# A change to a kernel

A Trainium2 kernel in raw Bass. Each change is traced through the code before it is run; then its result is given, and at the end why.

## The inputs

From the reference program:

~~~python
kernel_name = 'mk_seq_preln_d2_jaxref_r8_5d52ce'
~~~

The reference program's inputs, by name, type and shape:

~~~text
L0_attn_x: float32 [2, 512, 512]
L0_attn_wq: float32 [512, 512]
L0_attn_bq: float32 [512]
L0_attn_wk: float32 [512, 128]
L0_attn_bk: float32 [128]
L0_attn_wv: float32 [512, 128]
L0_attn_bv: float32 [128]
L0_ffn_w1: float32 [1376, 512]
L0_ffn_w2: float32 [1376, 512]
L0_ffn_w3: float32 [512, 1376]
L1_attn_W_in: float32 [2048, 512]
L1_attn_conv_w: float32 [1024, 4]
L1_attn_conv_b: float32 [1024]
L1_attn_Wx: float32 [64, 1024]
L1_attn_dt_ln_w: float32 [32]
L1_attn_b_ln_w: float32 [16]
L1_attn_c_ln_w: float32 [16]
L1_attn_Wdt: float32 [1024, 32]
L1_attn_dt_bias: float32 [1024]
L1_attn_A: float32 [1024, 16]
L1_attn_D_param: float32 [1024]
L1_attn_W_out: float32 [512, 1024]
L1_ffn_base_w: float32 [512, 512]
L1_ffn_base_b: float32 [512]
L1_ffn_A: float32 [64, 512]
L1_ffn_B: float32 [16, 512, 64]
L1_ffn_router_w: float32 [16, 512]
~~~

## The kernel

This version passes the check below. Parts that the changes do not touch are left out, as marked.

~~~python
# ... lines 1 to 3 stand in the diff
from concourse import mybir
F32 = mybir.dt.float32
BF16 = mybir.dt.bfloat16
U32 = mybir.dt.uint32
ALU = mybir.AluOpType
ACT = mybir.ActivationFunctionType
AXX = mybir.AxisListType.X
P = 128
NB, S, E = 2, 512, 512
NT = NB * S // P
TS_ = S // P
EC = E // P
BANK = 512
H, KV, HD = 32, 8, 16
REP = H // KV
GC = (REP + 1) * HD
QK = KV * GC
NG = NB * KV
PARTS = 6
KROWS = PARTS * HD
HF = 1376
# ... lines 25 to 45 stand in the diff
UNITS = DC * NB * NS
NE, RR = 16, 64
LC = RR + NE
NF4 = np.array([-1.0, -0.6961928009986877, -0.5250730514526367, -0.39491748809814453, -0.28444138169288635,
# ... lines 50 to 52 left out
EDGES = (NF4[:-1] + NF4[1:]) * np.float32(0.5)
STEPS = NF4[1:] - NF4[:-1]
# ... lines 55 to 70 left out
SIGNS = sign_args()
CONSTS = {}
def constants():
    at, parts = 0, []
# ... lines 75 to 88 left out
    for part in range(3):
# ... lines 90 to 98 left out
    put("edge_bias", np.tile(np.array([c for _, c in SIGNS], np.float32), (P, 1)))
# ... lines 100 to 104 left out
def build(nc, x, cst, wqkv, bqkv, w1, w2, w3, w_in, conv, wx, lnw, wdt, acol, w_out, base_w, base_b, lora_a, lora_b, out):
    ctx = ExitStack()
    with ctx:
        sem = lambda name: ctx.enter_context(nc.semaphore(name))
        arena = ctx.enter_context(nc.sbuf_tensor("arena", [P, 53200], F32))
        psum = ctx.enter_context(nc.psum_tensor("psum", [P, 8 * BANK], F32))
        def at(off, n, rows=P):
            return arena[0:rows, off:off + n]
        def at16(off, n, rows=P):
            return arena[0:rows, off:off + n // 2].bitcast(BF16)
        def bank(b, n=1, rows=P):
            return psum[0:rows, b * BANK:(b + n) * BANK]
# ... lines 117 to 119 left out
        C = at(8192, NCST)
        const = lambda name, rows=P: C[0:rows, CONSTS[name][0]:CONSTS[name][0] + CONSTS[name][1]]
# ... lines 122 to 129 left out
        R0 = small + 144 + 1024
# ... lines 131 to 151 left out
        TMP = at(o, TS_ * REP * HD).rearrange("p (t j d) -> p t j d", t=TS_, j=REP); o += TS_ * REP * HD
        assert o <= 39460, o
        o = R0
        HT = at(o, NH * NB * S).rearrange("p (h t) -> p h t", h=NH); o += NH * NB * S
# ... lines 156 to 176 stand in the diff
        U = at(R0, DC * NB * S).rearrange("p (c t) -> p c t", c=DC)
        GS = at(R0 + 8192, DC * NB * S).rearrange("p (c t) -> p c t", c=DC)
        CR = at(R0 + 16384, NS * NB * S).rearrange("p (n t) -> p n t", n=NS)
        CV = at(49192, 2 * NB * S).rearrange("p (k t) -> p k t", k=2)
# ... lines 181 to 189 left out
        PN = at(o + 3072, NB * S, SP_)
        WB = at16(o + 4096, 3 * NB * S, SP_).rearrange("p (k t) -> p k t", k=3)
# ... lines 192 to 198 left out
        SPL = at(o + 1024, 2 * S).rearrange("p (k t) -> p k t", k=2)
# ... lines 200 to 209 left out
        BB = at(o, E); o += E
        LG = at(o, NT * LC).rearrange("p (i n) -> p i n", i=NT); o += NT * LC
        PB = at(o, NT * NE).rearrange("p (i n) -> p i n", i=NT); o += NT * NE
        OH1 = at(o, NT * NE).rearrange("p (i n) -> p i n", i=NT); o += NT * NE
        OH2 = at(o, NT * NE).rearrange("p (i n) -> p i n", i=NT); o += NT * NE
# ... lines 215 to 221 stand in the diff
        ZT = at(o, 2 * NE * RR).rearrange("p (k c n) -> p k c n", k=2, c=8); o += 2 * NE * RR
        assert o <= R0 + 32768
        ld_x = [sem("ld_x0"), sem("ld_x1")]
        ld_const, ld_qkv, ld_w3, ld_wi, ld_scan, ld_wo, ld_moe = (
            sem(n) for n in ("ld_const", "ld_qkv", "ld_w3", "ld_wi", "ld_scan", "ld_wo", "ld_moe"))
        ld_w12 = [sem("ld_w12_%d" % k) for k in range(4)]
        init_done = sem("init_done")
        ln_var, ln_rstd, ln_xn, ln_tr, ln_ev = (sem(n) for n in ("ln_var", "ln_rstd", "ln_xn", "ln_tr", "ln_ev"))
        qkv_done, rope_read, rope_done, v_done = (sem(n) for n in ("qkv_done", "rope_read", "rope_done", "v_done"))
        sk_ready, sk_tr, qt_ev = (sem(n) for n in ("sk_ready", "sk_tr", "qt_ev"))
        max_ps, max_read, ms_ready, mt_tr, mt_ev, ld_rows = (
# ... lines 233 to 240 stand in the diff
            sem(n) for n in ("u_ps", "conv_done", "u_done", "g_ps", "gs_done", "ssm_ps", "ss_ev", "sq_done",
                             "ms_ps", "rr_done", "pn_done"))
        pick_done, bs_done, c_ps, c_ev_act, c_ev_dve = (
            sem(n) for n in ("pick_done", "bs_done", "c_ps", "c_ev_act", "c_ev_dve"))
        dt_ps, sp_done, mx_done, d_done, du_done = (sem(n) for n in ("dt_ps", "sp_done", "mx_done", "d_done", "du_done"))
        b_ps, da_done, dbu_done, scan_done, g_done, ysum, y_read, y_done = (
            sem(n) for n in ("b_ps", "da_done", "dbu_done", "scan_done", "g_done", "ysum", "y_read", "y_done"))
        abs_done = sem("abs_done")
        wo_ps, x_scan = sem("wo_ps"), sem("x_scan")
        lg_ps, lg_ev, lg_sub, lg_exp, route_done, z_done, z_tr, z_ev, out_ps, out_done, st_out = (
            sem(n) for n in ("lg_ps", "lg_ev", "lg_sub", "lg_exp", "route_done", "z_done", "z_tr", "z_ev", "out_ps",
                             "out_done", "st_out"))
        bias_done = sem("bias_done")
        dve_step, act_step, pool_step = sem("dve_step"), sem("act_step"), sem("pool_step")
# ... lines 255 to 258 left out
            def step(self, ins):
                self.n += 1
                ins.then_inc(self.s, 1)
                return self.n
            def wait(self, n=None):
                self.eng.wait_ge(self.s, self.n if n is None else n)
# ... lines 265 to 280 stand in the diff
            sp.dma_start(C, cst).then_inc(ld_const, 16)
            xv = x.rearrange("(i p) e -> p i e", p=P)
            sp.dma_start(X[:, 0:TS_, :], xv[:, 0:TS_, :]).then_inc(ld_x[0], 16)
            sp.dma_start(WQ, wqkv.rearrange("(c p) n -> p c n", p=P)).then_inc(ld_qkv, 16)
            sp.dma_start(BQ, bqkv.broadcast_to([P, 768])).then_inc(ld_qkv, 16)
            sp.dma_start(X[:, TS_:NT, :], xv[:, TS_:NT, :]).then_inc(ld_x[1], 16)
            def load_w12(h):
                n = ht_rows(h)
                sp.dma_start(WR[0:n, h % RING, 0, :], w1[h * P:h * P + n, :]).then_inc(ld_w12[h % RING], 16)
                sp.dma_start(WR[0:n, h % RING, 1, :], w2[h * P:h * P + n, :]).then_inc(ld_w12[h % RING], 16)
# ... lines 291 to 295 left out
            for g in range(NG):
                sp.wait_ge(mt_ev, g + 1)
                for m in range(2):
                    for j in range(REP):
                        sp.dma_start(QT[KROWS + m:KROWS + m + 1, g % 4, j, :],
                                     MTS[REP * m + j:REP * m + j + 1, g % 2, :]).then_inc(ld_rows, 16)
            for h in range(RING, NH):
# ... lines 303 to 311 stand in the diff
            sp.dma_start(LW, lnw).then_inc(ld_scan, 16)
            sp.dma_start(WD, wdt).then_inc(ld_scan, 16)
            sp.wait_ge(y_done, UNITS // NS // 2)
            sp.dma_start(WO, w_out.rearrange("(c p) n -> p c n", p=P)).then_inc(ld_wo, 16)
            sp.wait_ge(g_done, UNITS)
            sp.dma_start(BF, lora_b.rearrange("(c p) n -> p c n", p=P)).then_inc(ld_moe, 16)
            sp.dma_start(BW, base_w.rearrange("(c p) n -> p c n", p=P)).then_inc(ld_moe, 16)
            sp.dma_start(LA, lora_a.rearrange("(c p) n -> p c n", p=P)).then_inc(ld_moe, 16)
            sp.dma_start(BB, base_b.broadcast_to([P, E])).then_inc(ld_moe, 16)
            ov = out.rearrange("(i p) e -> p i e", p=P)
            for i in range(NT):
                sp.wait_ge(out_done, i + 1)
                sp.dma_start(ov[:, i, :], X[:, i, :]).then_inc(st_out, 16)
            sp.wait_ge(st_out, 16 * NT)
        @block.vector
        def _(dve):
            own = Steps(dve, dve_step)
            def statistics(k, half):
                tiles = range(TS_ * half, TS_ * half + TS_)
                if k == 0:
# ... lines 332 to 338 stand in the diff
                    n = own.step(V.bn_stats(ST6[:, i, :], X[:, i, :]))
                for i in tiles:
                    own.wait(n - TS_ + 1 + i % TS_)
                    m = own.step(V.bn_aggr(MV[:, i, :], ST6[:, i, :]))
                own.wait(m)
                V.tensor_scalar(VARE[:, tiles[0]:tiles[0] + TS_], MV[:, tiles[0]:tiles[0] + TS_, 1], 1e-5, None,
                                ALU.add).then_inc(ln_var, 1)
            def normalise(k, tiles=range(NT)):
                for i in tiles:
# ... lines 348 to 351 left out
                    V.tensor_scalar(XN[:, i % 2, :], X[:, i, :], MV[:, i, 0:1], RSTD[:, i:i + 1],
                                    ALU.subtract, ALU.mult).then_inc(ln_xn, 1)
# ... lines 354 to 384 left out
            def w3_prepare(part):
                blocks = W3F.rearrange("p (n k) -> p n k", k=BLK)
                if part < 2:
                    half = slice(43 * part, 43 * part + 43)
# ... lines 389 to 399 left out
                else:
                    half = slice(43 * (part - 3), 43 * (part - 3) + 43)
                    own.wait()
                    V.tensor_tensor(blocks[:, half], blocks[:, half],
                                    AM3[:, 3, half].unsqueeze(2).broadcast_to([P, 43, BLK]), ALU.mult).then_inc(w3_v, 1)
            def prepare(h):
                n = ht_rows(h)
                am = AM[0:n, h % RING]
                raw = WR[0:n, h % RING].rearrange("p w e -> p (w e)").rearrange("p (b k) -> p b k", k=BLK)
                dve.wait_ge(ld_w12[h % RING], 32 * (h // RING + 1))
                if h >= RING:
                    dve.wait_ge(dq_done, 2 * (h - RING + 1))
                own.step(V.tensor_reduce(am[:, 0, :], raw, AXX, ALU.max, apply_absolute_value=True))
                own.wait()
                own.step(V.tensor_scalar(am[:, 1, :], am[:, 0, :], 0.0, None, ALU.is_equal))
                own.wait()
                own.step(V.tensor_tensor(am[:, 2, :], am[:, 0, :], am[:, 1, :], ALU.add))
                own.wait()
                V.reciprocal(am[:, 3, :], am[:, 2, :]).then_inc(am_done, 1)
            def first_tile():
                dve.wait_ge(am_done, 1)
# ... lines 421 to 427 stand in the diff
                    prepare(0)
                    first_tile()
                if i >= 3:
# ... lines 431 to 444 left out
            def finish(g):
# ... lines 446 to 453 left out
                V.tensor_tensor(TMP, o_ps[:, :, :, 0:HD],
                                REC.unsqueeze(3).broadcast_to([P, TS_, REP, HD]), ALU.mult).then_inc(et_used, 1)
                dve.wait_ge(et_used, g + 1)
                xs = X[:, TS_ * b:TS_ * b + TS_, REP * HD * kv:REP * HD * kv + REP * HD]
                V.tensor_tensor(xs, xs, TMP.rearrange("p t j d -> p t (j d)"), ALU.add).then_inc(x_attn, 1)
            for n in range(-3, NG + 2):
                for t in range(TS_):
# ... lines 461 to 467 left out
                    if n == NG - 1:
                        if t == 0:
                            statistics(1, 0)
                        else:
# ... lines 472 to 537 stand in the diff
                    w = W3G[:, g, h * P:h * P + n].rearrange("p (b k) -> p b k", k=BLK // 2)
# ... lines 539 to 576 stand in the diff
            for c in range(DC):
                dve.wait_ge(u_ps, c + 1)
                if c >= 2:
                    dve.wait_ge(u_done, c - 1)
                ps = bank(0, 2).rearrange("p (b t) -> p b t", b=NB)
# ... lines 582 to 594 left out
            V.tensor_copy(PICK, const("pick", SP_).unsqueeze(2).broadcast_to([SP_, NS, P])).then_inc(pick_done, 1)
# ... lines 596 to 600 left out
            for dst, a in ((CS, 64), (BS, RK)):
                src, hi, mid, res = (t[a:a + NS] for t in (PN, WB[:, 0], WB[:, 1], RES2))
# ... lines 603 to 681 left out
            r8 = lambda q: R8[:, q, :]
            rb = lambda a, n: a.unsqueeze(2).broadcast_to([P, NT, n])
# ... lines 684 to 686 left out
            V.tensor_tensor(PB, LG[:, :, RR:LC], rb(r8(0), NE), ALU.subtract).then_inc(lg_sub, 1)
# ... lines 688 to 701 left out
            own.step(V.tensor_tensor(r8(3), V8[:, :, 0], V8[:, :, 1], ALU.add))
            own.wait()
            own.step(V.tensor_scalar(r8(0), r8(3), 1e-6, None, ALU.add))
            own.wait()
            own.step(V.reciprocal(r8(1), r8(0)))
# ... lines 707 to 719 stand in the diff
            def low_rank(i):
                if i >= 2:
                    dve.wait_ge(z_tr, i - 1)
                V.tensor_tensor(Z[:, i % 2], PB[:, i, :].unsqueeze(2).broadcast_to([P, NE, RR]),
                                LG[:, i, 0:RR].unsqueeze(1).broadcast_to([P, NE, RR]), ALU.mult).then_inc(z_done, 1)
# ... lines 725 to 732 left out
        def _(pool):
            own = Steps(pool, pool_step)
            def rstd(k):
                for half in range(2):
                    pool.wait_ge(ln_var, 2 * k + half + 1)
                    G_.tensor_tensor(RSTD[:, TS_ * half:TS_ * half + TS_], VARE[:, TS_ * half:TS_ * half + TS_],
                                     const("mhalf"), ALU.pow).then_inc(ln_rstd, 1)
            pool.wait_ge(ld_const, 16)
# ... lines 741 to 762 stand in the diff
                sk = SK[:, g % 2]
                q, k = sk[:, :, 0:REP], sk[:, :, REP]
                if part == 0:
# ... lines 766 to 781 left out
                else:
# ... lines 783 to 787 left out
                    G_.tensor_copy(k[:, :, 2, :], LO[:, :, REP]).then_inc(sk_ready, 1)
# ... lines 789 to 798 left out
            for n in range(-3, NG + 1):
                for t in range(TS_):
                    if n + 4 < NG:
                        stack(n + 4, t)
                    sums(early(SLOT(n, t)), early(SLOT(n, t) + 1))
                if 0 <= n + 2 < NG:
# ... lines 805 to 811 stand in the diff
                if k >= 2:
                    pool.wait_ge(dbu_done, NS * (k - 1))
                G_.tensor_tensor(DU[:, k % 2, :], D[:, k % 2, :], U[:, k // NB, k % NB * S:k % NB * S + S], ALU.mult)\
                  .then_inc(du_done, 1)
            def times_gate(k):
                pool.wait_ge(y_read, k + 1)
                g = GS[:, k // NB, k % NB * S:k % NB * S + S]
                G_.tensor_tensor(g, g, YT, ALU.mult).then_inc(y_done, 1)
# ... lines 820 to 822 left out
            for m in range(UNITS):
# ... lines 824 to 831 left out
                G_.tensor_tensor(G[:, m % GN, :], HS[m % 4], CR[:, m % NS, b * S:b * S + S], ALU.mult).then_inc(g_done, 1)
# ... lines 833 to 835 left out
        def _(act):
# ... lines 837 to 849 left out
            def exps(step, q):
# ... lines 851 to 853 left out
                act.wait_ge(st_ps, n + 1)
                A.activation(PR[:, step % 3, 2 * q:2 * q + 2, :],
                             bank(2 + 2 * q, 2).rearrange("p (j t) -> p j t", j=2), ACT.Exp, scale=HD ** -0.5)\
# ... lines 857 to 890 stand in the diff
                        exps(TS_ * n + t, 0)
                    signs(early(SLOT(n, t)), early(SLOT(n, t) + 1))
                    if t == 1 and 0 <= n + 1 < NG:
# ... lines 894 to 900 left out
                    if t == 0:
                        if n >= 1:
                            act.wait_ge(pv_done, TS_ * n)
# ... lines 904 to 936 stand in the diff
                A.activation(U[:, c, :], CV[:, c % 2, :], ACT.Silu).then_inc(u_done, 1)
                act.wait_ge(g_ps, c + 1)
                A.activation(GS[:, c, :], bank(2, 2), ACT.Silu).then_inc(gs_done, 1)
            act.wait_ge(ssm_ps, 1)
            A.activation(SQ, bank(4, 2)[0:SP_], ACT.Square).then_inc(sq_done, 1)
            A.activation(SS, bank(4, 2)[0:SP_], ACT.Copy).then_inc(ss_ev, 1)
# ... lines 943 to 945 left out
            A.activation(RMS, RMS, ACT.Exp, scale=-0.5).then_inc(rr_done, 1)
            def softplus(k, part):
                buf = SPL[:, k % 2, :]
                if part == 0:
# ... lines 950 to 952 left out
                    A.activation(buf, bank(6 + k % 2), ACT.Abs, bias=CP[:, k // NB, 5:6]).then_inc(abs_done, 1)
# ... lines 954 to 992 left out
        def _(pe):
# ... lines 994 to 1014 left out
            used = {"mt": 0, "qt": 0, "et": 0}
# ... lines 1016 to 1019 left out
            def turn_stack(g, r):
# ... lines 1021 to 1023 left out
                dst = bank(7)[0:KROWS].bitcast(BF16)
# ... lines 1025 to 1052 left out
            def values(step):
                g, t = step // TS_, step % TS_
                pe.wait_ge(exp_done, 2 * step + 2)
                if t == 0 and g:
                    pe.wait_ge(os_ev, g)
                for j in range(REP):
                    mm = T.matmul(bank(6)[32 * j:32 * j + 32], V1[:, TS_ * (g // KV) + t, g % KV, :],
                                  PR[:, step % 3, j, :], start=(t == 0), stop=(t == TS_ - 1))
                mm.then_inc(pv_done, 1)
# ... lines 1062 to 1087 left out
            pe.wait_ge(os_ev, NG)
            transpose_ln(1)
            def turn_w12(h):
                n = ht_rows(h)
                for w in range(2):
# ... lines 1093 to 1099 stand in the diff
            def turn_w3(p):
                n = ht_rows(p)
                pe.wait_ge(w3_dq, p + 1)
                if p >= 2:
                    pe.wait_ge(w3_ev, p - 1)
                for j in range(2):
                    for r in range(2):
                        mm = T.transpose(bank(p % 2)[0:n, (2 * j + r) * P:(2 * j + r) * P + P],
                                         W3R[:, j, r, p * P:p * P + n], ident)
                mm.then_inc(w3_tr, 1)
            def out_part(rng, i):
                k, (lo, hi) = NT * rng + i, Y_RANGES[rng]
                pe.wait_ge(ht_done, 2 * hi)
                pe.wait_ge(w3_ev, hi)
                if k == 0:
                    pe.wait_ge(ln_ev, 2 * NT)
                if k >= 2:
                    pe.wait_ge(x_ffn, k - 1)
                for h in range(lo, hi):
                    n = ht_rows(h)
# ... lines 1120 to 1128 stand in the diff
                for b in range(NB):
                    if h:
                        pe.wait_ge(ht_done, 2 * (h - 1) + b + 1)
                    for w in range(2):
                        for c in range(EC):
# ... lines 1134 to 1149 stand in the diff
            def to_ssm(c):
                pe.wait_ge(u_done, c + 1)
                for b in range(NB):
                    mm = T.matmul(bank(4 + b)[0:SP_], WX[:, c, :], U[:, c, b * S:b * S + S], start=(c == 0), stop=(c == DC - 1))
                if c == DC - 1:
                    mm.then_inc(ssm_ps, 1)
            for c in range(DC):
                for half in range(2):
                    if c:
                        pe.wait_ge((conv_done, gs_done)[half], c)
# ... lines 1160 to 1163 left out
                    mm.then_inc((u_ps, g_ps)[half], 1)
# ... lines 1165 to 1289 left out
~~~

## The check

Each version is built for the chip and then run in the instruction-level simulator with its race detector on. The run must end, and the outputs must be finite and agree with the reference within bounds. A version can fail by a data race, a semaphore race, a deadlock, NaN or inf, wrong values, a read of memory that it has not written, or a refusal by the build. The simulator fills memory that was never written with NaN and refuses most reads of bytes that still belong to an earlier tile. The race detector takes semaphore waits and drains, with what follows from them, as order. Queue order serves between TensorE's matmuls and transposes, except in the row-tile case below; on another engine it does not order a compute instruction's write after an earlier compute instruction's read, whatever the distance. It also counts as data races, when nothing orders them, two engines on one PSUM bank and 32-partition quadrant, reads included; two matmuls from different row tiles of one tiling mode into one bank and quadrant; and two Pool instructions in which different Q7 cores both read or both write the same 16 partitions, the cores being counted from each operand's start partition. A wait on an engine's compute instruction covers its earlier compute instructions. Most reads of SBUF or PSUM bytes last written under another tensor's name are refused, padding included.

## Change 1, to the kernel above

~~~diff
--- before.py
+++ after.py
@@ -1,3 +1,4 @@
+import itertools
 from contextlib import ExitStack
 import numpy as np
 import concourse.bass as bass
@@ -25,21 +26,38 @@
 NH = -(-HF // P)
 BLK = 64
 EDGES_N = 15
-W1, W2, W3 = range(3)
-SIGN_TILES = (2, 4, 6, 8, 10)
-PIECES = [(W1, 0), (W2, 0), (W3, 0), (W3, 1), (W3, 2), (W3, 3), (W2, 2), (W3, 4), (W2, 4), (W3, 5), (W2, 6), (W3, 6),
-          (W3, 7), (W2, 8), (W3, 8), (W2, 10), (W3, 9), (W3, 10)]
-SIGN_STEPS = EDGES_N * len(PIECES)
-EARLY_MAX = 82
-by_vector = lambda h: 0 if h == 0 else 1 if h in SIGN_TILES else 2
-W3_AFTER = {0: (0, 1), 1: (2, 3), 3: (4,), 4: (5,), 6: (6,), 8: (7,), 9: (8,), 10: (9, 10)}
-STEPS_BY = [80, 98, 114, 141, 154, 180, 193, 221, 234, 257, 270]
-for h_, by in enumerate(STEPS_BY):
-    assert h_ not in SIGN_TILES or by >= EDGES_N * (PIECES.index((W2, h_)) + 1)
-    assert all(by + 13 >= EDGES_N * (PIECES.index((W3, p)) + 1) for p in W3_AFTER.get(h_, ()))
-Y_RANGES = ((0, 4), (4, 8), (8, NH))
-Y_AFTER = {4: [(0, i) for i in range(0, 4)], 6: [(0, i) for i in range(4, 8)], 8: [(1, i) for i in range(0, 4)]}
-Y_LAST = [(1, i) for i in range(4, 8)]
+W12, W3 = range(2)
+PAIRS = [tuple(range(p, min(p + 2, NH))) for p in range(0, NH, 2)]
+EARLY = [(W12, 0), (W3, 0), (W3, 1)]
+LATE = [(W12, 1), (W12, 2), (W12, 3), (W12, 4), (W3, 2), (W12, 5), (W12, 6), (W12, 7), (W3, 3), (W12, 8), (W12, 9),
+        (W12, 10), (W3, 4), (W3, 5)]
+EARLY_STEPS = EDGES_N * len(EARLY)
+LATE_STEPS = EDGES_N * len(LATE)
+W3_EARLY_AFTER = {0: (0, 1), 1: (2, 3)}
+Y_RANGES = ((0, 4), (4, 8), (8, 10), (10, NH))
+NR = len(Y_RANGES)
+Y_AFTER = {(W3, 2): [(0, i) for i in range(0, 5)], (W12, 5): [(0, 5)], (W12, 6): [(0, 6)], (W12, 7): [(0, 7)],
+           (W3, 3): [(1, i) for i in range(0, 4)], (W12, 8): [(1, 4)], (W12, 9): [(1, 5)], (W12, 10): [(1, 6)],
+           (W3, 4): [(1, 7)] + [(2, i) for i in range(NT)], (W3, 5): [(3, i) for i in range(NT)]}
+def plan():
+    gate_up, turn, part = 6, 2, 3
+    at_, pe = {}, 0
+    for u, unit in enumerate([(W12, 0)] + LATE):
+        m, k = unit
+        pe = max(pe, EDGES_N * u) + turn
+        at_["evac", unit] = pe
+        if m == W12:
+            for b in range(NB):
+                pe += gate_up
+                at_["hidden", k, b] = pe + 1
+            if k in W3_EARLY_AFTER:
+                at_["evac_early", k] = pe + 1
+        for rng, i in Y_AFTER.get(unit, ()):
+            pe += -(-part * (Y_RANGES[rng][1] - Y_RANGES[rng][0]) // 4)
+            at_["out", rng, i] = pe + 1
+    return at_
+AT = plan()
+W3_BEFORE = {h: sum(len(PAIRS[k]) for m, k in LATE[:LATE.index((W12, h))] if m == W3) + 2 * min(h, 2) for h in range(1, NH)}
 DI, NS, RK, KC = 1024, 16, 32, 4
 DC = DI // P
 SP_ = 80
@@ -156,21 +174,22 @@
         DQ3 = at(o, NH * E).rearrange("p (h e) -> p h e", h=NH); o += NH * E
         DQT = at(o, 2 * 2 * E).rearrange("p (k w c h) -> p k w c h", k=2, w=2, c=EC); o += 2 * 2 * E
         SG = at(o, NB * S); o += NB * S
-        NTB = at(o, 2 * 2 * E).rearrange("p (k n) -> p k n", k=2); o += 4 * E
-        NACC = at(o, 2 * E); o += 2 * E
+        NMARK = 4
+        MARK = at(o, NMARK * 2 * E).rearrange("p (k n) -> p k n", k=NMARK); o += NMARK * 2 * E
+        NACC = at(o, 2 * 2 * E).rearrange("p (k n) -> p k n", k=2); o += 4 * E
         DQ = at(o, 2 * 2 * E).rearrange("p (k w e) -> p k w e", k=2, w=2); o += 4 * E
         assert o <= 39460, o
         AM3 = at(39460, 4 * 86).rearrange("p (q n) -> p q n", q=4)
         AMX = at(39804, 172).rearrange("p (g b) -> p g b", g=4)
-        W3A = at(39976, 2 * BANK).rearrange("p (k n) -> p k n", k=2)
+        EACC = [at(39976, 2 * BANK), at(R0 + 11008, 2 * BANK)]
+        EMARK = at(R0, 4 * BANK).rearrange("p (k n) -> p k n", k=2)
         W3F = at(41000, 4 * HF)
         W3R = at(41000, 4 * HF).rearrange("p (j r h) -> p j r h", j=2, r=2)
         W3G = at(41000, 4 * HF).rearrange("p (g h) -> p g h", g=4)
         RING = 4
         WR = at(46504, RING * 2 * E).rearrange("p (k w e) -> p k w e", k=RING, w=2)
         o = 46504 + RING * 2 * E
-        W3M = at(o, 2 * BANK).rearrange("p (k n) -> p k n", k=2); o += 2 * BANK
-        W3T = at(o, 2 * BANK).rearrange("p (k n) -> p k n", k=2); o += 2 * BANK
+        ETERM = at(o, 4 * BANK).rearrange("p (k n) -> p k n", k=2); o += 4 * BANK
         AM = at(o, RING * 4 * 16).rearrange("p (k q n) -> p k q n", k=RING, q=4); o += RING * 64
         assert o <= 53200, o
         WI = at(41000, EC * 2 * DI).rearrange("p (c n) -> p c n", c=EC)
@@ -215,7 +234,7 @@
         V8 = at(o, NT * 8).rearrange("p (i n) -> p i n", i=NT); o += NT * 8
         I8 = at(o, NT * 8).bitcast(U32).rearrange("p (i n) -> p i n", i=NT); o += NT * 8
         IF = at(o, NT * 2).rearrange("p (i n) -> p i n", i=NT); o += NT * 2
-        W12 = at(o, NT * 2).rearrange("p (i n) -> p i n", i=NT); o += NT * 2
+        ROUTE_W = at(o, NT * 2).rearrange("p (i n) -> p i n", i=NT); o += NT * 2
         R8 = at(o, 4 * NT).rearrange("p (q i) -> p q i", q=4); o += 4 * NT
         Z = at(o, 2 * NE * RR).rearrange("p (k e r) -> p k e r", k=2, e=NE)
         ZF = at(o, 2 * NE * RR).rearrange("p (k c n) -> p k c n", k=2, c=8); o += 2 * NE * RR
@@ -233,8 +252,9 @@
             sem(n) for n in ("max_ps", "max_read", "ms_ready", "mt_tr", "mt_ev", "ld_rows"))
         st_ps, exp_done, pv_done, os_ev, et_tr, et_used, x_attn = (
             sem(n) for n in ("st_ps", "exp_done", "pv_done", "os_ev", "et_tr", "et_used", "x_attn"))
-        am_done, w2_v, w3_v, w3_t, w3_add, w3_dq, w3_tr, w3_ev = (
-            sem(n) for n in ("am_done", "w2_v", "w3_v", "w3_t", "w3_add", "w3_dq", "w3_tr", "w3_ev"))
+        am_done, w3_v, e_term, e_add, w3_dq, w3_tr, w3_ev, mark_done = (
+            sem(n) for n in ("am_done", "w3_v", "e_term", "e_add", "w3_dq", "w3_tr", "w3_ev", "mark_done"))
+        mark_used = [sem("mark_used_lo"), sem("mark_used_hi")]
         nf_v, dq_done, dq_tr, dq_ev, gu_ps, silu_done, ht_done, y_ps, x_ffn = (
             sem(n) for n in ("nf_v", "dq_done", "dq_tr", "dq_ev", "gu_ps", "silu_done", "ht_done", "y_ps", "x_ffn"))
         u_ps, conv_done, u_done, g_ps, gs_done, ssm_ps, ss_ev, sq_done, ms_ps, rr_done, pn_done = (
@@ -265,16 +285,24 @@
         block = ctx.enter_context(nc.Block())
         V, A, G_, T = nc.vector, nc.scalar, nc.gpsimd, nc.tensor
         ht_rows = lambda h: min(P, HF - h * P)
-        early = lambda slot: min(slot * 9 // 10 + max(0, slot - 60) * 2 // 10, EARLY_MAX)
+        SLOT = lambda n, t: TS_ * (n + 3) + t
+        early = lambda slot: min(max(0, slot) * EARLY_STEPS // SLOT(NG - 1, 0), EARLY_STEPS)
         adds_after = lambda s: (EDGES_N - 1) * (s // EDGES_N) + s % EDGES_N
-        SLOT = lambda n, t: TS_ * (n + 3) + t
-        def piece(q):
-            m, h = PIECES[q]
-            return W3G[:, :, h * P:h * P + ht_rows(h)] if m == W3 else WR[0:ht_rows(h), h % RING, m, :]
-        def like(buf, q):
-            m, h = PIECES[q]
-            n = ht_rows(h)
-            return buf[:, 0:4 * n].rearrange("p (g h) -> p g h", g=4) if m == W3 else buf[0:n]
+        def codes(unit):
+            m, k = unit
+            if m == W12:
+                return WR[0:ht_rows(k), k % RING]
+            lo = PAIRS[k][0] * P
+            return W3G[:, :, lo:lo + sum(ht_rows(p) for p in PAIRS[k])]
+        def like(buf, unit):
+            m, k = unit
+            if m == W12:
+                return buf[0:ht_rows(k)].rearrange("p (w e) -> p w e", w=2)
+            n = sum(ht_rows(p) for p in PAIRS[k])
+            return buf[:, 0:4 * n].rearrange("p (g h) -> p g h", g=4)
+        def half_of(a, w):
+            n = a.shape[1] // 2
+            return a[:, n * w:n * w + n]
         STEP_SUM = float(np.float32(float(NF4[0]) + float(STEPS.astype(np.float64).sum()) / 2))
         @block.sync
         def _(sp):
@@ -303,9 +331,8 @@
                 sp.wait_ge(dq_done, 2 * (h - RING + 1))
                 load_w12(h)
             sp.wait_ge(dq_done, 2 * NH)
-            sp.wait_ge(w3_add, (EDGES_N - 1) * len(PIECES))
+            sp.wait_ge(w3_tr, NH)
             sp.dma_start(CP, conv.rearrange("(c p) n -> p c n", p=P)).then_inc(ld_scan, 16)
-            sp.wait_ge(w3_tr, NH)
             sp.dma_start(WI, w_in.rearrange("(c p) n -> p c n", p=P)).then_inc(ld_wi, 16)
             sp.dma_start(WX, wx.rearrange("(c p) n -> p c n", p=P)).then_inc(ld_scan, 16)
             sp.dma_start(AC, acol).then_inc(ld_scan, 16)
@@ -332,7 +359,7 @@
                     dve.wait_ge(ld_x[half], 16)
                 else:
                     dve.wait_ge((None, x_attn, x_ffn, x_scan)[k],
-                                (None, KV * (half + 1), 2 * NT + TS_ * (half + 1), TS_ * (half + 1))[k])
+                                (None, KV * (half + 1), (NR - 1) * NT + TS_ * (half + 1), TS_ * (half + 1))[k])
                 if k:
                     dve.wait_ge(ln_xn, NT * k)
                 for i in tiles:
@@ -421,7 +448,7 @@
                 for w in range(2):
                     v = WR[:, 0, w, :].rearrange("p (b k) -> p b k", k=BLK)
                     V.tensor_tensor(v, v, AM[:, 0, 3, w * (E // BLK):(w + 1) * (E // BLK)].unsqueeze(2)
-                                    .broadcast_to([P, E // BLK, BLK]), ALU.mult).then_inc(w2_v, 1)
+                                    .broadcast_to([P, E // BLK, BLK]), ALU.mult).then_inc(nf_v, 1)
             for i in range(NT):
                 rope(i)
                 if i == 1:
@@ -472,66 +499,44 @@
                             prepare(t)
             dve.wait_ge(et_tr, NG)
             dve.wait_ge(pv_done, NG * TS_)
-            def nf4(h):
+            def scaled(h):
                 n = ht_rows(h)
-                ws = by_vector(h)
-                am, wide = AM[0:n, h % RING], ws * E
-                v = WR[0:n, h % RING].rearrange("p w e -> p (w e)")[:, 0:wide]
-                acc = NACC[0:n, 0:wide]
-                b3 = lambda a: a.rearrange("p (b k) -> p b k", k=BLK)
-                rb = lambda a: a.unsqueeze(2).broadcast_to([n, wide // BLK, BLK])
+                b3 = WR[0:n, h % RING].rearrange("p w (b k) -> p (w b) k", k=BLK)
                 dve.wait_ge(am_done, h + 1)
-                if ws == 0:
-                    scale_codes(h)
-                    return
-                V.tensor_tensor(b3(v), b3(v), rb(am[:, 3, 0:wide // BLK]), ALU.mult).then_inc(nf_v, 1)
-                dve.wait_ge(nf_v, h)
-                dve.wait_ge(dq_done, 2 * h)
-                def edge(i):
-                    return own.step(V.tensor_scalar(NTB[0:n, i % 2, 0:wide], v, float(EDGES[i]), float(STEPS[i]),
-                                                    ALU.is_gt, ALU.mult))
-                edge(0)
-                last = edge(1)
-                own.wait(last)
-                added = own.step(V.scalar_tensor_tensor(acc, NTB[0:n, 0, 0:wide], float(NF4[0]), NTB[0:n, 1, 0:wide],
-                                                        ALU.add, ALU.add))
-                own.wait(added)
-                made = edge(2)
-                for i in range(3, EDGES_N + 1):
-                    before = added
-                    if i < EDGES_N:
-                        nxt = edge(i)
-                    own.wait(max(made, before))
-                    added = own.step(V.tensor_tensor(acc, acc, NTB[0:n, (i - 1) % 2, 0:wide], ALU.add))
-                    if i < EDGES_N:
-                        made = nxt
-                        own.wait(added)
-                    if i in (10, 12, 14):
-                        out_add(h - 1, i // 2 - 5)
-                    if i == 6 and h + 3 < NH:
-                        prepare(h + 3)
-                    if i == 12 and ws == 2:
-                        hidden(h - 1, 0)
-                        hidden(h - 1, 1)
-                own.wait(added)
-                scale_codes(h)
-            def scale_codes(h):
-                n, ws, am = ht_rows(h), by_vector(h), AM[0:ht_rows(h), h % RING]
-                b3 = lambda a: a.rearrange("p (b k) -> p b k", k=BLK)
+                V.tensor_tensor(b3, b3, AM[0:n, h % RING, 3].unsqueeze(2).broadcast_to([n, 2 * E // BLK, BLK]), ALU.mult)\
+                 .then_inc(nf_v, 1)
+            def edge(t):
+                u, i = divmod(t, EDGES_N)
+                unit = LATE[u]
+                mark, acc = like(MARK[:, t % NMARK], unit), like(NACC[:, u % 2], unit)
+                dve.wait_ge(mark_done, t + 1)
+                step = float(STEPS[i]) / 2
+                if i == 0 and u >= 2:
+                    if LATE[u - 2][0] == W12:
+                        dve.wait_ge(dq_done, 2 * (LATE[u - 2][1] + 1))
+                    else:
+                        dve.wait_ge(w3_dq, sum(len(PAIRS[k]) for k in range(LATE[u - 2][1] + 1)))
+                for w, used in enumerate(mark_used):
+                    part = half_of(acc, w)
+                    if i == 0:
+                        V.tensor_scalar(part, half_of(mark, w), step, STEP_SUM, ALU.mult, ALU.add).then_inc(used, 1)
+                    else:
+                        dve.wait_ge(used, t)
+                        V.scalar_tensor_tensor(part, half_of(mark, w), step, part, ALU.mult, ALU.add).then_inc(used, 1)
+            def scale_codes(h, acc, fused):
+                n, am = ht_rows(h), AM[0:ht_rows(h), h % RING]
                 for w in range(2):
                     if h >= 2:
                         dve.wait_ge(dq_tr, 2 * (h - 2) + w + 1)
                     dst = DQ[0:n, h % 2, w].rearrange("p (b k) -> p b k", k=BLK)
+                    src = acc[:, w].rearrange("p (b k) -> p b k", k=BLK)
                     scale = am[:, 0, w * (E // BLK):(w + 1) * (E // BLK)].unsqueeze(2).broadcast_to([n, E // BLK, BLK])
-                    if w < ws:
-                        V.tensor_tensor(dst, b3(NACC[0:n, w * E:w * E + E]), scale, ALU.mult).then_inc(dq_done, 1)
+                    if fused:
+                        V.scalar_tensor_tensor(dst, src, STEP_SUM, scale, ALU.add, ALU.mult).then_inc(dq_done, 1)
                     else:
-                        dve.wait_ge(w3_add, (EDGES_N - 1) * (PIECES.index((w, h)) + 1))
-                        V.scalar_tensor_tensor(dst, b3(WR[0:n, h % RING, w, :]), STEP_SUM, scale, ALU.add, ALU.mult)\
-                         .then_inc(dq_done, 1)
-            def w3_finish(h):
+                        V.tensor_tensor(dst, src, scale, ALU.mult).then_inc(dq_done, 1)
+            def w3_finish_early(h):
                 n = ht_rows(h)
-                dve.wait_ge(w3_add, (EDGES_N - 1) * (PIECES.index((W3, h)) + 1))
                 per = P // (BLK // 2)
                 nb = n // (BLK // 2)
                 for g in range(4):
@@ -539,38 +544,61 @@
                     ins = V.scalar_tensor_tensor(w, w, STEP_SUM, AMX[:, g, per * h:per * h + nb].unsqueeze(2)
                                                  .broadcast_to([P, nb, BLK // 2]), ALU.add, ALU.mult)
                 ins.then_inc(w3_dq, 1)
+            def w3_finish(k, acc):
+                per, at_ = P // (BLK // 2), 0
+                for p in PAIRS[k]:
+                    n = ht_rows(p)
+                    nb = n // (BLK // 2)
+                    src = acc[:, :, at_:at_ + n].rearrange("p g (b k) -> p g b k", k=BLK // 2)
+                    dst = W3G[:, :, p * P:p * P + n].rearrange("p g (b k) -> p g b k", k=BLK // 2)
+                    scale = AMX[:, :, per * p:per * p + nb].unsqueeze(3).broadcast_to([P, 4, nb, BLK // 2])
+                    V.tensor_tensor(dst, src, scale, ALU.mult).then_inc(w3_dq, 1)
+                    at_ += n
             def hidden(h, b):
                 n, t = ht_rows(h), slice(b * S, b * S + S)
                 dve.wait_ge(silu_done, 2 * h + b + 1)
                 V.tensor_tensor(HT[0:n, h, t], SG[0:n, t], bank(4 + b)[0:n], ALU.mult).then_inc(ht_done, 1)
-            def out_add(h, k):
-                if k < len(Y_AFTER.get(h, ())):
-                    out_tile(*Y_AFTER[h][k])
             def out_tile(rng, i):
                 n = NT * rng + i
                 dve.wait_ge(y_ps, n + 1)
                 if rng:
                     dve.wait_ge(x_ffn, n - NT + 1)
                 V.tensor_tensor(X[:, i, :], X[:, i, :], bank(6 + n % 2), ALU.add).then_inc(x_ffn, 1)
+            scaled(1)
             statistics(1, 1)
-            nf4(0)
+            dve.wait_ge(e_add, EDGES_N - 1)
+            scale_codes(0, codes((W12, 0)), True)
             normalise(1)
-            for p in W3_AFTER[0]:
-                w3_finish(p)
-            for h in range(1, NH):
-                nf4(h)
-                out_add(h - 1, 3)
-                if by_vector(h) < 2:
-                    hidden(h - 1, 0)
-                    hidden(h - 1, 1)
-                for p in W3_AFTER.get(h, ()):
-                    w3_finish(p)
-            hidden(NH - 1, 0)
-            hidden(NH - 1, 1)
-            for rng, i in Y_LAST + [(2, i) for i in range(NT)]:
-                out_tile(rng, i)
-                if (rng, i) == (2, TS_ - 1):
-                    statistics(2, 0)
+            dve.wait_ge(e_add, (EDGES_N - 1) * len(EARLY))
+            for p in range(4):
+                w3_finish_early(p)
+            for t in range(LATE_STEPS):
+                edge(t)
+                u, i = divmod(t, EDGES_N)
+                m, k = LATE[u]
+                if m == W12 and i == 4 and k + 1 < NH:
+                    scaled(k + 1)
+                if m == W12 and i == 7 and k + 3 < NH:
+                    prepare(k + 3)
+                for h, b in itertools.product(range(NH), range(NB)):
+                    if t + 1 == AT["hidden", h, b]:
+                        hidden(h, b)
+                for rng, j in itertools.product(range(NR), range(NT)):
+                    if t + 1 == AT["out", rng, j]:
+                        out_tile(rng, j)
+                if i == EDGES_N - 1:
+                    for used in mark_used:
+                        dve.wait_ge(used, t + 1)
+                    if m == W12:
+                        scale_codes(k, like(NACC[:, u % 2], LATE[u]), False)
+                    else:
+                        w3_finish(k, like(NACC[:, u % 2], LATE[u]))
+            for rng in range(1, NR):
+                for i in range(NT):
+                    if AT["out", rng, i] > LATE_STEPS:
+                        out_tile(rng, i)
+                    if (rng, i) == (NR - 1, TS_ - 1):
+                        statistics(2, 0)
             statistics(2, 1)
             normalise(2)
             dve.wait_ge(ld_scan, 16 * 5)
@@ -707,13 +735,13 @@
             own.wait()
             own.step(V.tensor_scalar(r8(2), r8(1), 0.5, None, ALU.mult))
             own.wait()
-            own.step(V.tensor_tensor(W12, V8[:, :, 0:2], rb(r8(2), 2), ALU.mult))
+            own.step(V.tensor_tensor(ROUTE_W, V8[:, :, 0:2], rb(r8(2), 2), ALU.mult))
             iota = const("iota").unsqueeze(1).broadcast_to([P, NT, NE])
             for k, oh in enumerate((OH1, OH2)):
                 own.wait()
                 own.step(V.tensor_tensor(oh, iota, rb(IF[:, :, k], NE), ALU.is_equal))
                 own.wait()
-                own.step(V.tensor_tensor(oh, oh, rb(W12[:, :, k], NE), ALU.mult))
+                own.step(V.tensor_tensor(oh, oh, rb(ROUTE_W[:, :, k], NE), ALU.mult))
             own.wait()
             own.step(V.tensor_tensor(PB, OH1, OH2, ALU.add))
             own.wait()
@@ -741,22 +769,15 @@
             rstd(0)
             def sums(lo, hi):
                 for s in range(lo, hi):
-                    q, i = divmod(s, EDGES_N)
+                    u, i = divmod(s, EDGES_N)
                     if i:
                         k = adds_after(s)
-                        pool.wait_ge(w3_t, s + 1)
+                        pool.wait_ge(e_term, s + 1)
                         if k > 1:
-                            pool.wait_ge(w3_add, k - 1)
-                        acc = like(W3A[:, q % 2], q)
-                        dst = piece(q) if i == EDGES_N - 1 else acc
-                        G_.tensor_tensor(dst, acc, like(W3T[:, s % 2], q), ALU.add).then_inc(w3_add, 1)
-                    if i == EDGES_N // 2 + 1 and q + 1 < len(PIECES) and PIECES[q + 1][0] != W3 and q > 0:
-                        h = PIECES[q + 1][1]
-                        n = ht_rows(h)
-                        pool.wait_ge(am_done, h + 1)
-                        w = piece(q + 1).rearrange("p (b k) -> p b k", k=BLK)
-                        G_.tensor_tensor(w, w, AM[0:n, h % RING, 3, E // BLK:2 * E // BLK].unsqueeze(2)
-                                         .broadcast_to([n, E // BLK, BLK]), ALU.mult).then_inc(w2_v, 1)
+                            pool.wait_ge(e_add, k - 1)
+                        acc = like(EACC[u % 2], EARLY[u])
+                        dst = codes(EARLY[u]) if i == EDGES_N - 1 else acc
+                        G_.tensor_tensor(dst, acc, like(ETERM[:, s % 2], EARLY[u]), ALU.add).then_inc(e_add, 1)
             def stack(g, part):
                 b, kv = g // KV, g % KV
                 r = R[:, TS_ * b:TS_ * b + TS_, GC * kv:GC * kv + GC].rearrange("p t (s d) -> p t s d", d=HD)
@@ -805,7 +826,7 @@
                     split_max(n + 2)
             s0 = early(SLOT(NG, TS_))
             rstd(1)
-            sums(s0, SIGN_STEPS)
+            sums(s0, EARLY_STEPS)
             rstd(2)
             def times_u(k):
                 pool.wait_ge(d_done, k + 1)
@@ -857,34 +878,46 @@
                  .then_inc(exp_done, 1)
             made = {}
             def sign(s):
-                q, i = divmod(s, EDGES_N)
-                if i == 0 and PIECES[q][0] == W3:
+                u, i = divmod(s, EDGES_N)
+                unit = EARLY[u]
+                if s == 0:
+                    act.wait_ge(nf_v, 2)
+                if i == 0 and unit[0] == W3:
                     act.wait_ge(w3_v, 2)
-                if i == 0 and PIECES[q][0] != W3:
-                    act.wait_ge(w2_v, sum(m != W3 for m, _ in PIECES[:q + 1]))
                 if s >= 2:
-                    act.wait_ge(w3_t, s - 1)
-                rows = P if PIECES[q][0] == W3 else ht_rows(PIECES[q][1])
-                made[s] = own.step(A.activation(like(W3M[:, s % 2], q), piece(q), ACT.Sign, scale=float(SIGNS[i][0]),
-                                                bias=const("edge_bias", rows)[:, i:i + 1]))
+                    act.wait_ge(e_term, s - 1)
+                src = codes(unit)
+                made[s] = own.step(A.activation(like(EMARK[:, s % 2], unit), src, ACT.Sign, scale=float(SIGNS[i][0]),
+                                                bias=const("edge_bias", src.shape[0])[:, i:i + 1]))
             def signs(lo, hi):
                 for s in range(lo, hi):
-                    q, i = divmod(s, EDGES_N)
+                    u, i = divmod(s, EDGES_N)
                     if s == 0:
                         sign(0)
-                    if s + 1 < SIGN_STEPS:
+                    if s + 1 < EARLY_STEPS:
                         sign(s + 1)
                     own.wait(made[s])
                     if i == 0:
-                        dst = W3A[:, q % 2]
-                        if q >= 2:
-                            act.wait_ge(w3_add, (EDGES_N - 1) * (q - 1))
+                        dst = EACC[u % 2]
+                        if u >= 2:
+                            act.wait_ge(e_add, (EDGES_N - 1) * (u - 1))
                     else:
-                        dst = W3T[:, s % 2]
+                        dst = ETERM[:, s % 2]
                         if s >= 3:
-                            act.wait_ge(w3_add, adds_after(s - 2))
-                    A.activation(like(dst, q), like(W3M[:, s % 2], q), ACT.Copy, scale=float(STEPS[i]) / 2)\
-                     .then_inc(w3_t, 1)
+                            act.wait_ge(e_add, adds_after(s - 2))
+                    A.activation(like(dst, EARLY[u]), like(EMARK[:, s % 2], EARLY[u]), ACT.Copy,
+                                 scale=float(STEPS[i]) / 2).then_inc(e_term, 1)
+            def mark(t):
+                u, i = divmod(t, EDGES_N)
+                unit = LATE[u]
+                if i == 0 and unit[0] == W12:
+                    act.wait_ge(nf_v, unit[1] + 2)
+                if t >= NMARK:
+                    for used in mark_used:
+                        act.wait_ge(used, t - NMARK + 1)
+                src = codes(unit)
+                A.activation(like(MARK[:, t % NMARK], unit), src, ACT.Sign, scale=float(SIGNS[i][0]),
+                             bias=const("edge_bias", src.shape[0])[:, i:i + 1]).then_inc(mark_done, 1)
             for n in range(-3, NG + 1):
                 for t in range(TS_):
                     if 0 <= n < NG:
@@ -904,33 +937,45 @@
                             if n >= 3:
                                 act.wait_ge(et_tr, n - 2)
                             A.activation(OS[:, (n - 1) % 2, :], bank(6), ACT.Copy).then_inc(os_ev, 1)
-            s = early(SLOT(NG, TS_))
-            signs(s, s + 1)
-            s += 1
+            signs(early(SLOT(NG, TS_)), EARLY_STEPS)
+            for t in range(2):
+                mark(t)
             evac_ln(1)
-            for h in range(NH):
+            def evac_w12(h):
                 n = ht_rows(h)
-                signs(s, STEPS_BY[h])
-                s = STEPS_BY[h]
                 for w in range(2):
                     act.wait_ge(dq_tr, 2 * h + w + 1)
                     if h >= 2:
                         act.wait_ge(gu_ps, 2 * (h - 1))
                     A.activation(DQT[:, h % 2, w, :, 0:n], bank(w).rearrange("p (c h) -> p c h", c=EC)[:, :, 0:n], ACT.Copy)\
                      .then_inc(dq_ev, 1)
-                for b in range(2):
-                    to = min(STEPS_BY[h] + (8, 13)[b], SIGN_STEPS) if h < NH - 1 else SIGN_STEPS
-                    signs(s, to)
-                    s = to
-                    act.wait_ge(gu_ps, 2 * h + b + 1)
-                    if h:
-                        act.wait_ge(ht_done, 2 * (h - 1) + b + 1)
-                    A.activation(SG[0:n, b * S:b * S + S], bank(2 + b)[0:n], ACT.Silu).then_inc(silu_done, 1)
-                for p in W3_AFTER.get(h, ()):
-                    m = ht_rows(p)
-                    act.wait_ge(w3_tr, p + 1)
-                    A.activation(DQ3[0:m, p, :].rearrange("p (j q r) -> p j r q", j=2, r=2),
-                                 bank(p % 2)[0:m].rearrange("p (j r q) -> p j r q", j=2, r=2), ACT.Copy).then_inc(w3_ev, 1)
+            def silu(h, b):
+                n = ht_rows(h)
+                act.wait_ge(gu_ps, 2 * h + b + 1)
+                if h:
+                    act.wait_ge(ht_done, 2 * (h - 1) + b + 1)
+                A.activation(SG[0:n, b * S:b * S + S], bank(2 + b)[0:n], ACT.Silu).then_inc(silu_done, 1)
+            def evac_w3(p):
+                m = ht_rows(p)
+                act.wait_ge(w3_tr, p + 1)
+                A.activation(DQ3[0:m, p, :].rearrange("p (j q r) -> p j r q", j=2, r=2),
+                             bank(p % 2)[0:m].rearrange("p (j r q) -> p j r q", j=2, r=2), ACT.Copy).then_inc(w3_ev, 1)
+            for t in range(2, max(AT.values()) + 1):
+                if t < LATE_STEPS:
+                    mark(t)
+                for u, (m, k) in enumerate([(W12, 0)] + LATE):
+                    if t == AT["evac", (m, k)] and m == W12:
+                        evac_w12(k)
+                    if t == AT["evac", (m, k)] and m == W3:
+                        for p in PAIRS[k]:
+                            evac_w3(p)
+                for h in range(NH):
+                    if t == AT.get(("evac_early", h)):
+                        for p in W3_EARLY_AFTER[h]:
+                            evac_w3(p)
+                    for b in range(NB):
+                        if t == AT["hidden", h, b] - 1:
+                            silu(h, b)
             evac_ln(2)
             for c in range(DC):
                 act.wait_ge(conv_done, c + 1)
@@ -1093,7 +1138,7 @@
                     pe.wait_ge(dq_done, 2 * h + w + 1)
                     if h and w == 0:
                         pe.wait_ge(dq_ev, 2 * h)
-                        pe.wait_ge(w3_ev, max(1, sum(len(W3_AFTER.get(k, ())) for k in range(h))))
+                        pe.wait_ge(w3_ev, W3_BEFORE[h])
                     for c in range(EC):
                         mm = T.transpose(bank(w)[:, c * P:c * P + n], DQ[0:n, h % 2, w, c * P:c * P + P], ident[0:n, 0:n])
                     mm.then_inc(dq_tr, 1)
@@ -1120,9 +1165,8 @@
                     mm = T.matmul(bank(6 + k % 2), HT[0:n, h, i * P:i * P + P], DQ3[0:n, h, :],
                                   start=(h == lo), stop=(h == hi - 1))
                 mm.then_inc(y_ps, 1)
-            for h in range(NH):
+            def gate_up(h):
                 n = ht_rows(h)
-                turn_w12(h)
                 pe.wait_ge(dq_ev, 2 * (h + 1))
                 if h == 0:
                     pe.wait_ge(ln_ev, 2 * NT)
@@ -1134,16 +1178,19 @@
                             mm = T.matmul(bank(2 + 2 * w + b)[0:n], DQT[:, h % 2, w, c, 0:n], XNT[:, c, b * S:b * S + S],
                                           start=(c == 0), stop=(c == EC - 1))
                     mm.then_inc(gu_ps, 1)
-                for p in W3_AFTER.get(h, ()):
-                    if p < 2:
-                        pe.wait_ge(dq_ev, 2 * (h + 1))
-                    turn_w3(p)
-                for rng, i in Y_AFTER.get(h, ()):
+            for m, k in [(W12, 0)] + LATE:
+                if m == W12:
+                    turn_w12(k)
+                    gate_up(k)
+                    for p in W3_EARLY_AFTER.get(k, ()):
+                        turn_w3(p)
+                else:
+                    for p in PAIRS[k]:
+                        turn_w3(p)
+                for rng, i in Y_AFTER.get((m, k), ()):
                     out_part(rng, i)
-            for rng, i in Y_LAST + [(2, i) for i in range(NT)]:
-                out_part(rng, i)
             transpose_ln(2)
-            pe.wait_ge(x_ffn, 3 * NT)
+            pe.wait_ge(x_ffn, NR * NT)
             pe.wait_ge(ld_wi, 16)
             pe.wait_ge(ld_scan, 16 * 5)
             pe.wait_ge(ln_ev, 3 * NT)
~~~

### Trace

1. Hunks in order.
 - Tables: `PIECES` becomes `EARLY` (3 units, 45 steps) and `LATE` (14 units, 210 steps); `plan()` fills `AT`; `W3_BEFORE`.
 - Buffers: `MARK` (4 × 1024 words), `NACC` (2 × 1024), `EACC`, `EMARK` at `R0`, `ETERM`; `W12` in `build` becomes `ROUTE_W`.
 - Semaphores: `e_term`, `e_add`, `mark_done`, `mark_used[2]`; `w2_v` merges into `nf_v`.
 - Helpers `early`, `codes`, `like`, `half_of`; SP's wait before `CP`; the `statistics` counts.
 - Vector: `scaled`, `edge`, `scale_codes`, `w3_finish`, a new main loop. Pool: `sums`. ScalarE: `sign`, `mark`, a new loop. TensorE: unit order, `W3_BEFORE`, `NR * NT`.

2. Coverage. NH = 11, so `PAIRS` has six entries, the last `(10,)` with 96 rows. `EARLY` holds W3 pairs 0 and 1 (p 0..3), `LATE` pairs 2..5 (p 4..10), and W12 0..10 all appear. The widest unit is 4 × 256 = 1024 words, which one `MARK`, `NACC` or `ETERM` slot holds. `half_of` splits axis 1: 2 into 1+1, 4 into 2+2.

3. Space. From 50600, `ETERM` takes 2048 and `AM` 256, ending at 52904, as before. From `R0`: 11264 + 5632 + 2048 + 1024 + 4096 + 2048 + 2048 = 28160 words, 3072 more than before. `assert o <= 39460` then needs R0 ≤ 11300. The lines fixing `small` are left out, so this total cannot be formed.

4. Do the early pipelines keep order? SLOT(15,0) = 72, so `early(slot)` = slot·45//72, clamped at 45. `sign(s)` waits `e_term >= s-1`, freeing `EMARK[s%2]`. The term copy waits `e_add >= adds_after(s-2)`; s = 17 gives 14, which covers step 13, the last user of `ETERM[1]`. Unit 2 reuses `EACC[0]` after `e_add >= 14`, the last add of unit 0. Pool's final add into `codes` waits `e_term >= s+1`, later than every `Sign` read of that unit. Ordered.

5. Could ScalarE now block on `w3_v` too soon? `sign(15)` is issued with s = 14, at slot 23 (n = 2, t = 3); before, W3 was met around slot 33. The calls to `w3_prepare` are left out, though `if i >= 3:` in the eight-trip rope loop leaves five trips for five parts. The printed lines show no cycle.

6. `EMARK` at `R0` and `EACC[1]` at `R0 + 11008` are written while attention runs. Against later owners: `HT[0]` and `DQ3[0]` follow Vector's wait `e_add >= 42`, whose last add waited `e_term >= 45`. Against earlier owners the layout lines are left out; the printed guards are `nf_v >= 2` and ScalarE's own earlier waits. This stays open.

7. `mark(0)` writes over attention space. It waits `nf_v >= 3`, raised by `scaled(1)`, which follows `dve.wait_ge(et_tr, NG)` and `dve.wait_ge(pv_done, NG * TS_)`. The wait also covers Vector's earlier instructions, so `TMP` is released. `DQ` is written after `statistics(1, 1)` waited `x_attn`.

8. Late ring. `mark(t)` waits both `mark_used >= t-3`: t = 4 needs 1, edge 0's increment; t = 209 needs 206. `edge(t)` waits `mark_done >= t+1` and, for i > 0, `used >= t`, so the accumulation in place is ordered. At u = 2, i = 0, `dq_done >= 4` shows `NACC[0]` read. After (W3,2), `w3_dq >= 6`: four early increments plus two. At a unit's end Vector waits `used >= t+1` before scaling. Closed.

9. Ring `WR` and `AM`. `scaled(k+1)` at i = 4 needs `am_done >= k+2`; at k = 1 four tiles are prepared. `prepare(4)` at i = 7 waits `dq_done >= 2`, met by `scale_codes(0)`. `mark(15)` wants `nf_v >= 4`, given by `scaled(2)` at t = 4. The last, (W12,10), needs 12 = 2 + 10. SP reloads follow `dq_done`, which follows the marks.

10. `plan()` by hand. u0: evac 2, hidden 9 and 15, early evac 15. u1: 17, 24, 30, early evac 30. u5 (W3,2): evac 77, outs 81, 84, 87, 90, 93. u6: 94, 101, 107, out 110. u9: 145, outs 149 to 158. u12: 193, 200, 206, out 209. u13: 210, out (1,7) at 214, (2,7) at 230. u14: 231, (3,7) at 240. All hidden calls are at most 206, so the loop of 210 issues them; outs above 210 go to the tail once, in `y_ps` order.

11. Deadlock? Vector's `hidden(0,0)` at t = 8 needs `silu`, issued by ScalarE at iteration 8 after `mark(8)`, which needs only edge 4. Evac 94 needs `dq_tr` for h = 5; TensorE reaches it after `out_part(0,4)`, which waits `x_ffn >= 3`, Vector's t = 86. ScalarE at 94 is not needed by t = 86. Evac 17 needs `w3_ev >= 2`, issued by ScalarE at 15. Out (1,0) at t = 148 needs `w3_ev >= 8`, from 145. In the tail, evac 231 follows the (2,i) parts, which wait only on earlier tail tiles. At the front, Vector waits `e_add` after `statistics(1, 1)`, so Pool's `rstd(1)` can pass. No cycle.

12. PSUM. Banks 0 and 1: `turn_w12(h)` waits `dq_ev` and `W3_BEFORE` = 2, 4, 4, 4, 6, 6, 6, 8, 8, 8 for h = 1..10; `turn_w3(p)` follows a `gate_up` that waited `dq_ev`, and `w3_ev >= p-1` frees its bank. Banks 2 to 5 wait `ht_done`; banks 6 and 7 wait `x_ffn >= k-1`. The Trainium skill says two engines on one bank and quadrant collide; these waits separate them.

13. Values. `edge(0)` gives mark·step/2 + `STEP_SUM` and later edges add the rest, so the unfused `tensor_tensor` scaling matches; early units add `STEP_SUM` in the fused form. `w3_finish` scales `[P, 4, nb, 32]` by `AMX` broadcast, three free dims. `x_ffn` totals 32: statistics wait 28 and 32.

14. SP drops the full-add wait before `CP`; `dq_done >= 22` and `w3_tr >= 11` both follow Vector's `e_add` wait, so scratch reads are over.

15. Everything printed closes. The riskiest new access is ScalarE's early write to `EMARK` at `R0`, guarded by `act.wait_ge(nf_v, 2)`, with earlier owners unseen; a race there is the chief alternative, then the space assert. The forecast is a pass.

Verdict before the run: it passes the check (chance of passing: 68 in 100).

### Result

The version passed the check. It also gave the right result on a Trainium2 chip.

## Why change 1 passed

A near version deadlocked:

~~~text
DeadlockException: Deadlock detected!
simulate(): machine quiescent with 26 timeline(s) still parked — deadlock:
  core 0 I-11064: parked on SemWait { wait: SyncWait { sync_type: semaphore, id: 145, ant_name: Some("w3_ev"), wait_mode: sem_ge_imm, wait_value: Some(2), wait_reg: None }, receive_overhead_ns: 29 }
  core 0 I-1372: parked on SemWait { wait: SyncWait { sync_type: semaphore, id: 146, ant_name: Some("mark_done"), wait_mode: sem_ge_imm, wait_value: Some(20), wait_reg: None }, receive_overhead_ns: 11 }
[cut]
~~~

From that version to this one (the hunks that bear on the fault; 6 others are left out):

~~~diff
--- before.py
+++ after.py
@@ -29,15 +30,33 @@
 PAIRS = [tuple(range(p, min(p + 2, NH))) for p in range(0, NH, 2)]
 EARLY = [(W12, 0), (W3, 0), (W3, 1)]
-LATE = [(W12, h) for h in range(1, NH)] + [(W3, k) for k in range(2, len(PAIRS))]
+LATE = [(W12, 1), (W12, 2), (W12, 3), (W12, 4), (W3, 2), (W12, 5), (W12, 6), (W12, 7), (W3, 3), (W12, 8), (W12, 9),
+        (W12, 10), (W3, 4), (W3, 5)]
 EARLY_STEPS = EDGES_N * len(EARLY)
 LATE_STEPS = EDGES_N * len(LATE)
-LATE_END = {unit: EDGES_N * (k + 1) for k, unit in enumerate(LATE)}
-LATE_END[(W12, 0)] = 0
 W3_EARLY_AFTER = {0: (0, 1), 1: (2, 3)}
 Y_RANGES = ((0, 4), (4, 8), (8, 10), (10, NH))
 NR = len(Y_RANGES)
-Y_AFTER = {4: [(0, i) for i in range(0, 2)], 5: [(0, i) for i in range(2, 4)], 6: [(0, i) for i in range(4, 6)],
-           7: [(0, i) for i in range(6, 8)]}
-Y_W3 = {3: 1, 4: 2, 5: 3}
+Y_AFTER = {(W3, 2): [(0, i) for i in range(0, 5)], (W12, 5): [(0, 5)], (W12, 6): [(0, 6)], (W12, 7): [(0, 7)],
+           (W3, 3): [(1, i) for i in range(0, 4)], (W12, 8): [(1, 4)], (W12, 9): [(1, 5)], (W12, 10): [(1, 6)],
+           (W3, 4): [(1, 7)] + [(2, i) for i in range(NT)], (W3, 5): [(3, i) for i in range(NT)]}
+def plan():
+    gate_up, turn, part = 6, 2, 3
+    at_, pe = {}, 0
+    for u, unit in enumerate([(W12, 0)] + LATE):
+        m, k = unit
+        pe = max(pe, EDGES_N * u) + turn
+        at_["evac", unit] = pe
+        if m == W12:
+            for b in range(NB):
+                pe += gate_up
+                at_["hidden", k, b] = pe + 1
+            if k in W3_EARLY_AFTER:
+                at_["evac_early", k] = pe + 1
+        for rng, i in Y_AFTER.get(unit, ()):
+            pe += -(-part * (Y_RANGES[rng][1] - Y_RANGES[rng][0]) // 4)
+            at_["out", rng, i] = pe + 1
+    return at_
+AT = plan()
+W3_BEFORE = {h: sum(len(PAIRS[k]) for m, k in LATE[:LATE.index((W12, h))] if m == W3) + 2 * min(h, 2) for h in range(1, NH)}
 DI, NS, RK, KC = 1024, 16, 32, 4
 DC = DI // P
@@ -945,21 +961,20 @@
                 A.activation(DQ3[0:m, p, :].rearrange("p (j q r) -> p j r q", j=2, r=2),
                              bank(p % 2)[0:m].rearrange("p (j r q) -> p j r q", j=2, r=2), ACT.Copy).then_inc(w3_ev, 1)
-            for t in range(NMARK - 1, LATE_STEPS + NMARK):
+            for t in range(2, max(AT.values()) + 1):
                 if t < LATE_STEPS:
                     mark(t)
-                for h in range(NH):
-                    end = LATE_END[W12, h]
-                    if t == end + 3:
-                        evac_w12(h)
-                    for b in range(NB):
-                        if t == end + (11, 18)[b]:
-                            silu(h, b)
-                    if t == end + 20:
-                        for p in W3_EARLY_AFTER.get(h, ()):
-                            evac_w3(p)
-                for k in range(2, len(PAIRS)):
-                    if t == LATE_END[W3, k] + 3:
+                for u, (m, k) in enumerate([(W12, 0)] + LATE):
+                    if t == AT["evac", (m, k)] and m == W12:
+                        evac_w12(k)
+                    if t == AT["evac", (m, k)] and m == W3:
                         for p in PAIRS[k]:
                             evac_w3(p)
+                for h in range(NH):
+                    if t == AT.get(("evac_early", h)):
+                        for p in W3_EARLY_AFTER[h]:
+                            evac_w3(p)
+                    for b in range(NB):
+                        if t == AT["hidden", h, b] - 1:
+                            silu(h, b)
             evac_ln(2)
             for c in range(DC):
@@ -1124,5 +1139,5 @@
                     if h and w == 0:
                         pe.wait_ge(dq_ev, 2 * h)
-                        pe.wait_ge(w3_ev, 2 * min(h, 2))
+                        pe.wait_ge(w3_ev, W3_BEFORE[h])
                     for c in range(EC):
                         mm = T.transpose(bank(w)[:, c * P:c * P + n], DQ[0:n, h % 2, w, c * P:c * P + P], ident[0:n, 0:n])
~~~

The tightest spot is ScalarE's queue between two evacuations. `turn_w12(1)` cannot transpose until `w3_ev` is 2, and `evac_w12(1)` then waits on the `dq_tr` those transposes raise, so ScalarE must issue `evac_w3(0)` and `evac_w3(1)` before `evac_w12(1)`.

Here `plan()` gives `at_["evac_early", 0]` = 15 and `at_["evac", (W12, 1)]` = 17. For the second early pair the figures are 30 and 32.

The near version used fixed offsets: `if t == end + 3:` with end 15 put `evac_w12(1)` at 18, while `if t == end + 20:` with end 0 put the early W3 evacuation at 20. ScalarE therefore stopped at iteration 18 on `dq_tr`, TensorE stopped on `w3_ev` >= 2, and neither could move.

The message fits. `w3_ev` wait value 2 is likely `turn_w12(1)`. Marks 0 to 18 had been issued, so `mark_done` was 19, and Vector's `edge(19)` parked on 20. ScalarE's own park lies in the cut part.

The rule comes from the code and the message: on one queue, an instruction that another engine waits for must be placed ahead of one that waits on what that engine does after that wait.

The trace in hindsight. Step 11 decided it: "Evac 17 needs w3_ev >= 2, issued by ScalarE at 15" is the relation that the near version broke, and both numbers recount. Step 11 is also false in "wait only on earlier tail tiles": `out_part(2,0)` has k = 16 and waits `x_ffn` >= 15, which is tile (1,6), issued in the loop at t = 208; it also waits `ht_done` >= 20 and `w3_ev` >= 10. The order still holds. The other figures recount. Steps 3, 5 and 6 rested on left-out lines: the space total, the calls to `w3_prepare`, and the earlier owners of `EMARK` and `EACC[1]`. The pass settles them for the checker: the assert held, and no race or cycle was found there.

To carry over. When a change places one engine's evacuations by computed step numbers, check for each pair that the evacuation another engine waits for is issued before the one that waits on that engine's result.
